# A change to a kernel

A Trainium2 kernel in raw Bass. Each change is traced through the code before it is run; then its result is given, and at the end why.

## The inputs

From the reference program:

~~~python
kernel_name = 'mk_conv_preact_d1_conv_nhwc768_r2_8650c2'
_drawn_inputs = setup_inputs
def setup_inputs(seed: int=0):
    np.random.seed(seed)
    _w = jnp.asarray
    def _rec_inputs():
        import jax
        import jax.numpy as jnp
        _gk = jax.random.key(seed)
        x = -0.0002221 + 1 * jax.random.normal(jax.random.fold_in(_gk, 1), (8, 32, 32, 384), jnp.float32)
        return x
    x = _rec_inputs()
    def _L0_conv_setup():
        import jax, jax.numpy as jnp
        import numpy as np
        DIM = 384
        NUM_BLOCKS = 4
        BLOCK = DIM // NUM_BLOCKS
        SCALE = 0.02
        def _block_mul(t, w):
            return jnp.einsum('...bd,bdk->...bk', t, w)
        key = jax.random.key(seed)
        ks = jax.random.split(key, 7)
        x = jax.random.normal(ks[0], (8, 32, 32, DIM), dtype=jnp.float32)
        w1 = SCALE * jax.random.normal(ks[1], (2, NUM_BLOCKS, BLOCK, BLOCK), dtype=jnp.float32)
        b1 = SCALE * jax.random.normal(ks[2], (2, NUM_BLOCKS, BLOCK), dtype=jnp.float32)
        w2 = SCALE * jax.random.normal(ks[3], (2, NUM_BLOCKS, BLOCK, BLOCK), dtype=jnp.float32)
        b2 = SCALE * jax.random.normal(ks[4], (2, NUM_BLOCKS, BLOCK), dtype=jnp.float32)
        lim = 1.0 / np.sqrt(DIM)
        bias_w = jax.random.uniform(ks[5], (DIM, DIM), minval=-lim, maxval=lim, dtype=jnp.float32)
        bias_b = jax.random.uniform(ks[6], (DIM,), minval=-lim, maxval=lim, dtype=jnp.float32)
        return {'x': x, 'w1': w1, 'b1': b1, 'w2': w2, 'b2': b2, 'bias_w': bias_w, 'bias_b': bias_b}
    _L0_conv_all = _L0_conv_setup()
    _L0_conv_in = {k: v for k, v in _L0_conv_all.items() if k in ('w1', 'b1', 'w2', 'b2', 'bias_w', 'bias_b')}
    del _L0_conv_all
    return {'x': x, 'L0_conv_w1': _L0_conv_in['w1'], 'L0_conv_b1': _L0_conv_in['b1'], 'L0_conv_w2': _L0_conv_in['w2'], 'L0_conv_b2': _L0_conv_in['b2'], 'L0_conv_bias_w': _L0_conv_in['bias_w'], 'L0_conv_bias_b': _L0_conv_in['bias_b']}
def setup_inputs(seed=0):
    import zlib
    import numpy as np
    out = dict(_drawn_inputs(seed))
    spreads = {}
    factors = {'L0_conv_b1': 8.0}
    for name, (base, spread) in spreads.items():
        noise = np.random.default_rng([zlib.crc32(name.encode()), seed]).standard_normal(out[name].shape)
        drawn = base * np.exp(spread * noise) if base else spread * noise
        out[name] = jnp.asarray(drawn.astype(out[name].dtype))
    for name, factor in factors.items():
        out[name] = (out[name] * factor).astype(out[name].dtype)
    return out
~~~

## The kernel

This version passes the check below. Parts that the changes do not touch are left out, as marked.

~~~python
import numpy as np
import concourse.bass as bass
from concourse import mybir
from contextlib import ExitStack
BATCHES, SIDE, CH = 8, 32, 384
BLOCKS, BC = 4, 96
GROUP = 12
TILES = 8
NT = 3
KT = NT + 1
PIX = SIDE * SIDE
GN_EPS = 1e-5
LOAD_PIECES = ((0, 0, 96, 0, 0, 0), (0, 96, 128, 0, 1, 0), (1, 0, 64, 0, 1, 32), (1, 64, 128, 1, 0, 0), (2, 0, 32, 1, 0, 64), (2, 32, 128, 1, 1, 0))
WIDE_PIECES = ((0, 0, 64, 0, 0, 0), (1, 0, 64, 0, 1, 32), (1, 64, 128, 1, 0, 0), (2, 64, 128, 1, 1, 32))
SMALL_PIECES = ((0, 64, 96, 0, 0, 64), (0, 96, 128, 0, 1, 0), (2, 0, 32, 1, 0, 64), (2, 32, 64, 1, 1, 0))
ROOT = float(np.sqrt(SIDE))
def by_unit(a):
    a = np.moveaxis(a, -3, -1)
    return np.stack([a[..., 0, :, :, :], np.roll(a[..., 1, :, :, :], 1, axis=-3)], axis=-4)
def fourier_tables():
    w = np.arange(SIDE)
    width = np.zeros((2, 4, SIDE, 2, 2, 2, 16))
# ... lines 23 to 95 left out
def group_tables():
    own = np.zeros((128, 128))
    block3 = np.zeros((128, 128))
    for a in range(128):
        for b in range(128):
            if a % 4 < 3 and b % 4 < 3 and (a // 4 * 3 + a % 4) // GROUP == (b // 4 * 3 + b % 4) // GROUP:
                own[a, b] = 1 / GROUP
            if a % 4 == 3 and b % 4 == 3 and a // 16 == b // 16:
                block3[a, b] = 1 / GROUP
    return own, block3
Y_SCALE = 64.0
H_SCALE = 32.0
P_SCALE = 8.0
Z_EVAC = 2.0 ** -7 / P_SCALE
H_EVAC = 1 / H_SCALE
G_EVAC = 2.0 ** -12
W_TOP = 8.0
TAB, TAB16 = {}, {}
TABW = TAB16W = 0
# ... lines 115 to 123 left out
    tab = np.zeros((128, TABW))
    tab16 = np.zeros((128, TAB16W))
    def put(name, a):
        table, place = (tab, TAB) if name in TAB else (tab16, TAB16)
        table[:a.shape[0], place[name][0]:place[name][1]] = a.reshape(a.shape[0], -1)
# ... lines 129 to 141 left out
    for tile, first, last, _, ri, _ in LOAD_PIECES:
# ... lines 143 to 155 left out
    tab = tab.astype(np.float32)
    high = tab16.astype(np.float16)
    low = (tab16 - high).astype(np.float16)
    return tab, np.stack([high, low], axis=1), marks.astype(np.float16)
def spectral_block_kernel(nc, x, w1, b1, b1h, w2, w2t, b2, bias_wt, bias_b, tab_d, tab16_d, marks_d, out):
# ... lines 161 to 163 left out
    ALU = mybir.AluOpType
    ACT = mybir.ActivationFunctionType
    AX = mybir.AxisListType
    ctx = ExitStack()
    with ctx:
        def sb(name, shape, dt=f32):
            return ctx.enter_context(nc.sbuf_tensor(name, shape, dt))
        def sem(name):
            return ctx.enter_context(nc.semaphore(name))
        x_sb = [sb(f"x_sb{p}", [128, TILES, CH]) for p in range(2)]
        yraw = sb("yraw", [128, NT, 2, 512])
# ... lines 175 to 180 left out
        o_sb = sb("o_sb", [128, TILES, CH])
        tab = sb("tab", [128, TABW])
        tab16 = sb("tab16", [128, 2, TAB16W], f16)
        w1R = sb("w1R", [128, 2, BLOCKS, 2, BC], f16)
# ... lines 185 to 204 left out
        std_t = sb("std_t", [128, NT])
        rstd = sb("rstd", [128, NT])
        newton = sb("newton", [128, NT])
        junk = sb("junk", [128, 768])
# ... lines 209 to 223 left out
        def view(buf, at, rows, *dims):
            n = int(np.prod(dims))
            names = "abcd"[:len(dims)]
            flat = buf[0:rows, at:at + n]
            return flat.rearrange(f"k ({' '.join(names)}) -> k {' '.join(names)}", **dict(zip(names, dims)))
# ... lines 229 to 237 left out
        psum = ctx.enter_context(nc.psum_tensor("bank", [128, 8, 512], f32))
        banks = [psum[:, i, :] for i in range(8)]
        y_bank = banks[0:2]
        b_bank = banks[2:5]
        c_bank = banks[5:8]
        def rho_bank(j, more):
            if j < 6:
                at = (2, 0 if more else 4)[j % 2]
                return psum[:, at:at + 2, :]
            return (b_bank[2] if more else c_bank[1], b_bank[0])[j - 6]
        def spec_bank(u):
            return (*c_bank, y_bank[0], *b_bank[0:2], *c_bank)[u]
        p1_bank = (y_bank[1], b_bank[2])
        EARLY = 3
        o_bank = [*b_bank, y_bank[1]]
        def g_bank(gi, more):
            return y_bank[gi] if gi < 2 and not more else c_bank[gi % 3]
        x_loaded = [[sem(f"x_loaded{p}{h}") for h in range(2)] for p in range(2)]
        width_in = sem("width_in")
        consts_in = sem("consts_in")
        tables_in = sem("tables_in")
        w1_in = sem("w1_in")
        b1_in = sem("b1_in")
        w2_in = sem("w2_in")
        bias_in = sem("bias_in")
        shift_in = sem("shift_in")
        b2_ready = sem("b2_ready")
        shift_ready = sem("shift_ready")
        added_ready = sem("added_ready")
        b1_high = sem("b1_high")
        shift_prod = sem("shift_prod")
        x_shifted = sem("x_shifted")
        y3_ready = sem("y3_ready")
        stored = [sem(f"stored{h}") for h in range(2)]
# ... lines 272 to 278 left out
        bias_ready = sem("bias_ready")
        peak_ready = sem("peak_ready")
        peak_reduced = sem("peak_reduced")
        s1_ready = sem("s1_ready")
        s2_ready = sem("s2_ready")
        prep = sem("prep")
        y_prod = sem("y_prod")
        y_raw = sem("y_raw")
        y_sq = sem("y_sq")
        dve_step = sem("dve_step")
        mean_prod = sem("mean_prod")
        var_prod = sem("var_prod")
        std_ready = sem("std_ready")
        yh_ready = sem("yh_ready")
        yl_ready = sem("yl_ready")
        z_prod, zh_ready, zl_ready = sem("z_prod"), sem("zh_ready"), sem("zl_ready")
        spec_prod = sem("spec_prod")
        b1_ready = sem("b1_ready")
        rh_ready, rl_ready = sem("rh_ready"), sem("rl_ready")
        rho_prod, rhoh_ready, rhol_ready = sem("rho_prod"), sem("rhoh_ready"), sem("rhol_ready")
        g_prod, gh_ready, gl_ready = sem("g_prod"), sem("gh_ready"), sem("gl_ready")
        o_prod = sem("o_prod")
        o_ready = sem("o_ready")
        SHORT_UNITS = (3, 7)
        Y_ITEMS = 2 * NT
        MEANS, MOMENTS, VAR_READ, CENTRED = 6, 19, 20, 27
        NSTEP = 27
        def T(name, rows=128):
            if name in TAB:
                return tab[0:rows, TAB[name][0]:TAB[name][1]]
            return tab16[0:rows, :, TAB16[name][0]:TAB16[name][1]]
        width = T("width").rearrange("k (a m) -> k a m", a=2)
# ... lines 311 to 319 left out
        def w1_loads():
            for q in range(3):
                for ri in range(2):
                    yield w1raw[q:128:4, 0:3, ri, :], w1[ri, 0:3].rearrange("b (i q) n -> q i b n", q=3)[q]
            for c in range(3):
                yield w1raw[32 * c:32 * c + 32, 3, :, :], w1[:, 3, :, :].rearrange("a (i c) n -> c i a n", c=3)[c]
        def b1_loads():
            yield b1raw[:, :, :], b1h.rearrange("(o h) n -> o h n", o=1).to_broadcast([128, 2, CH])
        def w2_loads():
            for tile, first, last, k, ri, ch in LOAD_PIECES:
                of = w2[ri].rearrange("(p k) c n -> k c p n", k=2)[k][ch:ch + last - first]
                yield w2raw[first:last, :, tile, :], of
                if ri:
                    of = w2[0].rearrange("(p k) c n -> k c p n", k=2)[k][ch:ch + last - first]
                    yield w2real[first:last, :, tile, :], of
            for ri in range(2):
                yield w2T[:, :, ri, :], w2t[ri].rearrange("b k n -> k b n")
            yield w2imag[:, :, :], w2[1].rearrange("b k n -> k b n")
        def shift_loads():
            yield b2rows[:, :], b2.rearrange("a b n -> a (b n)")
            yield b2col[:, :], b2[0].rearrange("b n -> n b")
            yield bias_all[:, :], bias_b.rearrange("(o n) -> o n", o=1).to_broadcast([128, CH])
        def bias_loads():
            for q in range(3):
                yield biasraw[q:128:4, :, :], bias_wt[0:288, :].rearrange("(b i q) n -> q i b n", q=3, b=3)[q]
            yield biasraw[3:128:4, :, :], bias_wt[288:384, :].rearrange("(i b) n -> i b n", b=3)
        N_W1, N_B1, N_W2, N_BIAS, N_SHIFT = (len(list(loads())) for loads in (w1_loads, b1_loads, w2_loads, bias_loads, shift_loads))
        N_ZERO = 6
        WIDTH_COLS = TAB["width"][1]
        def place(part, t):
            return (t + part) % 4
        def rho_columns(s, j):
            return rho[:, s, j // 3, j % 3, :, 16:80].rearrange("k t (a m) -> k a t m", a=2)
        def rho_sums(bank):
            return bank[:, :, 0:256].rearrange("k a (t m) -> k a t m", t=TILES)
        def rho_third(s, half, at):
            return rho[:, s, half, :, :, at:at + 12].rearrange("k b t m -> k (b t) m")
        def full_units(ct):
            one = yraw[:, ct, 0, 0:384]
            return bass.AP(one.tensor, one.offset, [one.ap[0], [640, 2], one.ap[1]])
        def block_columns(bank, blk):
            if blk < 3:
                return bank[:, 0:3 * BC].rearrange("p (q c i) -> p q c i", q=3, c=3)[:, :, blk, :]
            return bank[:, 3 * BC:CH]
        def rho_x(s, half, bank):
            pairs = [(rho[:, s, half, :, :, at:at + 4].rearrange("k a t m -> k (a t) m"), bank[:, of:of + 96].rearrange("k (t m) -> k t m", m=4))
                     for of, at in ((0, 12), (128, 76))]
            return pairs + [(rhoX[:, s, half, :, 12:14], bank[:, 256:352].rearrange("k (a c) -> k a c", a=3)[:, :, 0:2])]
# ... lines 368 to 372 left out
        def w2_form(rows, part, slot):
            return w2f[rows, :, part, BC * slot:BC * slot + BC].rearrange("k b (q i) -> k b i q", q=3)
        def w2_product(tile):
            bank, at = ((c_bank[0], 0), (c_bank[0], 2 * BC), (c_bank[1], 0))[tile]
            return bank[:, at:at + 2 * BC].rearrange("k (p n) -> k p n", p=2)
        def by_group(v):
            return v.rearrange("k b (i q) -> k b i q", q=3)
        def shift_columns(to, *of):
            def split(v, first, permuted):
                if permuted:
                    v = v.rearrange("k (c i q) -> k c i q", c=3, q=4)
                    return v[:, :, :, 0:3] if first else v[:, :, :, 3]
                if first:
                    return v[:, 0:3 * BC].rearrange("k (c i q) -> k c i q", c=3, q=3)
                return v[:, 3 * BC:CH].rearrange("k (i c) -> k c i", c=3)
            return [[split(to, first, True)] + [split(v, first, False) for v in of] for first in (True, False)]
        block = ctx.enter_context(nc.Block())
        @block.sync
        def _(sp):
            def load(b, p):
                for h in range(2):
                    sp.dma_start(x_sb[p][:, 4 * h:4 * h + 4, :].rearrange("p t c -> p (t c)"),
                                 x[b, :, h * 4 * CH:(h + 1) * 4 * CH]).then_inc(x_loaded[p][h], 16)
            sp.dma_start(tab[:, 0:WIDTH_COLS], tab_d[:, 0:WIDTH_COLS]).then_inc(width_in, 16)
            load(0, 0)
            sp.dma_start(b1small[:, :], b1.rearrange("a b n -> (a b) n")).then_inc(w1_in, 16)
            sp.wait_ge(w1_zeroed, 1)
            for dst, src in w1_loads():
                sp.dma_start(dst, src).then_inc(w1_in, 16)
            sp.dma_start(tab[:, WIDTH_COLS:TABW], tab_d[:, WIDTH_COLS:TABW]).then_inc(consts_in, 16)
            sp.wait_ge(zeroed, N_ZERO)
            with nc.allow_non_contiguous_dma(reason="one column of 96 per block"):
                for dst, src in w2_loads():
                    sp.dma_start(dst, src).then_inc(w2_in, 16)
            for dst, src in bias_loads():
                sp.dma_start(dst, src).then_inc(bias_in, 16)
            sp.dma_start(tab16[:, :, :], tab16_d).then_inc(tables_in, 16)
            for dst, src in b1_loads():
                sp.dma_start(dst, src).then_inc(b1_in, 16)
            with nc.allow_non_contiguous_dma(reason="one column of 96 per block"):
                for dst, src in shift_loads():
                    sp.dma_start(dst, src).then_inc(shift_in, 16)
            load(1, 1)
            def store(b, tiles=TILES // 2):
                for t in range(0, TILES, tiles):
                    sp.wait_ge(o_ready, 8 * b + 8 + t + tiles)
                    sp.dma_start(out[b, :, t * CH:(t + tiles) * CH],
                                 o_sb[:, t:t + tiles, :].rearrange("p t c -> p (t c)")).then_inc(stored[t // 4], 16)
            def block3_rows(b, p):
                for c in range(NT):
                    sp.wait_ge(yh_ready, NT * b + c + 1)
                    sp.wait_ge(yl_ready, NT * b + c + 1)
                    sp.dma_start(y[p][32 * c:32 * c + 32, :, NT, :, :].rearrange("k s a n -> k s (a n)"),
                                 y[p][3:128:4, :, c, :, :].rearrange("k s a n -> k s (a n)")).then_inc(y3_ready, 16)
            block3_rows(0, 0)
            for b in range(BATCHES - 2):
                block3_rows(b + 1, (b + 1) % 2)
                store(b)
                load(b + 2, b % 2)
            block3_rows(BATCHES - 1, 1)
            store(BATCHES - 2)
            store(BATCHES - 1, tiles=1)
            for h in range(2):
                sp.wait_ge(stored[h], 16 * BATCHES + 16 * TILES // 2)
        @block.tensor
        def _(pe):
            def mm(o, lhsT, rhs, start, stop, **kw):
                return nc.tensor.matmul(o, lhsT, rhs, start=start, stop=stop, **kw)
            def p1(b, p, m, first=False):
                h, ct = m // NT, m % NT
                if m >= 2 or not first:
                    pe.wait_ge(y_raw, Y_ITEMS * b + m - 1)
                if m == 0 and not first:
                    pe.wait_ge(o_ready, 8 * b)
                if m == 1 and not first:
                    pe.wait_ge(zh_ready, 9 * b)
                    pe.wait_ge(zl_ready, 9 * b)
                if ct == 0:
                    pe.wait_ge(x_loaded[p][h], (b - p) * 8 + 16)
                for i in range(4):
                    t = 4 * h + i
                    src = x_sb[p][:, t, 128 * ct:128 * ct + 128]
                    last = mm(p1_bank[m % 2][:, 128 * i:128 * i + 128], src, width[:, 0 if t == 0 else 1, :], True, True)
                last.then_inc(y_prod, 1)
            def group_mean(src, at):
                return mm(y_bank[0][:, at:at + NT], groups, src[:, :], True, True)
            def mean(b):
                pe.wait_ge(y_raw, Y_ITEMS * (b + 1))
                pe.wait_ge(dve_step, NSTEP * b + MEANS)
                group_mean(mean_in, 0).then_inc(mean_prod, 1)
            def variance(b):
                pe.wait_ge(dve_step, NSTEP * b + MOMENTS)
                group_mean(var_in, 8).then_inc(var_prod, 1)
            def mm3(o, S, W, start, stop, **kw):
                mm(o, S[0], W[0], start, False, **kw)
                mm(o, S[0], W[1], False, False, **kw)
                return mm(o, S[1], W[0], False, stop, **kw)
            def c1(b, p, first):
                pe.wait_ge(yh_ready, NT * b + 2)
                pe.wait_ge(yl_ready, NT * b + 2)
                if first:
                    pe.wait_ge(w1r_ready, 2)
                    pe.wait_ge(w1i_ready, 4)
                for u in range(9):
                    if first and u == 3:
                        shift_product()
                    if u == 6:
                        p3_half(b, 0, first)
                    if u == 4:
                        pe.wait_ge(yh_ready, NT * b + 3)
                        pe.wait_ge(yl_ready, NT * b + 3)
                        pe.wait_ge(y3_ready, 16 * NT * (b + 1))
                    if u < 3:
                        pe.wait_ge(o_ready, 8 * b + 5 + u)
                    else:
                        pe.wait_ge(zh_ready, 9 * b + u - 2)
                        pe.wait_ge(zl_ready, 9 * b + u - 2)
                    bank = b_bank[u % 3]
                    if u < 8:
                        half, t = u // 4, u % 4
                        for k in range(2):
                            blk = 2 * half + k
                            K = 128 if blk < 3 else BC
                            o = bank[:, 192 * k:192 * k + 192]
                            for part, w in ((0, w1R), (1, w1I)):
                                at = 128 * place(part, t)
                                S = [y[p][0:K, s, blk, part, at:at + 128] for s in range(2)]
                                W = [w[0:K, s, blk, :, :].rearrange("k a n -> k (a n)") for s in range(2)]
                                last = mm3(o, S, W, part == 0, part == 1)
                    else:
                        for blk in range(BLOCKS):
                            K = 128 if blk < 3 else BC
                            columns = [[y[p][0:K, s, blk, of, 480 - 384 * of:512 - 384 * of] for s in range(2)] for of in range(2)]
                            for part, of in ((0, 0), (0, 1), (1, 0), (1, 1)):
                                at = 64 * part + 32 * of
                                W = [w1R[0:K, s, blk, part, :] for s in range(2)]
                                last = mm3(bank[at:at + 32, 96 * blk:96 * blk + 96], columns[of], W, True, True)
                    last.then_inc(z_prod, 1)
            def shift_product():
                pe.wait_ge(shift_in, 16 * N_SHIFT)
                pe.wait_ge(b2_ready, BLOCKS)
                mm(c_bank[2][:, 0:CH], T("impulse", 2), b2rows[:, :], True, False, skip_group_check=True)
                for blk in range(BLOCKS):
                    last = mm(c_bank[2][:, BC * blk:BC * blk + BC], b2row0[:, blk, :], w2imag[:, blk, :], False, blk == BLOCKS - 1, skip_group_check=True)
                last.then_inc(shift_prod, 1)
            def p3_half(b, half, first):
                if half == 0:
# ... lines 520 to 525 left out
                    pe.wait_ge(gl_ready, 8 * b + 8)
                    pe.wait_ge(dve_step, NSTEP * b + VAR_READ)
                    pe.wait_ge(zh_ready, 9 * b + 4)
                    pe.wait_ge(zl_ready, 9 * b + 4)
                else:
                    pe.wait_ge(rl_ready, 9 * b + 2)
                    pe.wait_ge(zh_ready, 9 * b + 8)
# ... lines 533 to 544 left out
            def p3_last(b):
                pe.wait_ge(rl_ready, 9 * b + 3)
                pe.wait_ge(zh_ready, 9 * b + 9)
                pe.wait_ge(zl_ready, 9 * b + 9)
                both = b1rows[0:32, :, :].rearrange("k h (b a n) -> k (h b) a n", b=2, a=2)
                for ri in range(2):
                    mm(spec_bank(8)[64 * ri:64 * ri + 64, 0:CH], b1ones[0:32, 0:64], both[:, :, ri, :], True, False, skip_group_check=True)
                mm3(spec_bank(8)[:, 0:CH], [xf[:, s, :] for s in range(2)], [z[:, s, 8, :] for s in range(2)], False, True, skip_group_check=True).then_inc(spec_prod, 1)
# ... lines 553 to 619 left out
            def c2_rho(b, gi, more, first):
# ... lines 621 to 636 left out
                last.then_inc(g_prod, 1)
            def p6(b, tiles):
                for t in tiles:
                    if t >= 4:
                        pe.wait_ge(o_ready, 8 * b + 8 + t - 3)
                    pe.wait_ge(gh_ready, 8 * b + 8 + t + 1)
                    pe.wait_ge(gl_ready, 8 * b + 8 + t + 1)
                    bank, table = o_bank[t % 4][:, 0:CH], 0 if t == 0 else 1
                    mm(bank, inv[:, 0, table, :], g[:, 0, t, :], True, False)
                    mm(bank, inv[:, 1, table, :], g[:, 0, t, :], False, False)
                    mm(bank, inv_low[:, 0, table, :], g[:, 1, t, :], False, True).then_inc(o_prod, 1)
            def image(b, p, more=True, first=False):
                c1(b, p, first)
                for m in range(Y_ITEMS):
                    if more:
                        p1(b + 1, 1 - p, m)
                    if m == 0:
                        p3_half(b, 1, first)
                    if m == 2:
                        p3_last(b)
                    if not more and m > 2:
                        c2_bias(b, p, 0, more, first, cts=[m - 3])
                p4(b, p, more, first)
                pe.wait_ge(rhoh_ready, 8 * b + 7)
                pe.wait_ge(rhol_ready, 8 * b + 7)
                for gi in range(8):
                    if gi >= 3:
                        c2_bias(b, p, gi, more, first)
                    if gi == 7:
                        p6(b, range(EARLY))
                    c2_rho(b, gi, more, first)
                    if gi == 1 and more:
                        mean(b + 1)
                    if gi == 3 and more:
                        variance(b + 1)
                p6(b, range(EARLY, TILES))
            pe.wait_ge(width_in, 16)
            for m in range(Y_ITEMS):
                p1(0, 0, m, first=True)
# ... lines 676 to 691 left out
        def _(pool):
            def all_peak(own, over_all):
                nc.gpsimd.partition_all_reduce(over_all, own, 128, bass.bass_isa.ReduceOp.max).then_inc(peak_reduced, 1)
# ... lines 695 to 702 left out
            def add_map(b):
                tiles = x_sb[b % 2]
                pool.wait_ge(y_prod, Y_ITEMS * (b + 1))
                nc.gpsimd.tensor_tensor(tiles[:, 0, :], tiles[:, 0, :], added[:, 0, :], ALU.add).then_inc(x_shifted, 1)
                for t in range(1, TILES):
                    nc.gpsimd.tensor_tensor(tiles[:, t, :], tiles[:, t, :], added[:, 1, :], ALU.add).then_inc(x_shifted, 1)
            pool.wait_ge(added_ready, 2)
            pool.wait_ge(shift_ready, 2)
            for b in range(BATCHES):
                pool.wait_ge(dve_step, NSTEP * min(b + 2, BATCHES))
                add_map(b)
        @block.scalar
        def _(act):
            def y_copy(b, m):
                h, ct = m // NT, m % NT
                act.wait_ge(y_prod, Y_ITEMS * b + m + 1)
                nc.scalar.activation(yraw[:, ct, :, :].rearrange("k a (m t) -> k (a m) t", t=TILES)[:, :, 4 * h:4 * h + 4],
                                     p1_bank[m % 2][:, :].rearrange("k (t m) -> k m t", t=4), ACT.Copy).then_inc(y_raw, 1)
            def square(b, ct):
                act.wait_ge(y_raw, Y_ITEMS * b + NT + ct + 1)
                columns = yraw[:, ct, :, :].rearrange("k a m -> k (a m)")
                if ct:
                    act.wait_ge(y_sq, 2 * NT * b + 2 * ct)
                nc.scalar.activation(junk[:, 0:768].rearrange("k (a m) -> k a m", m=384), full_units(ct),
                                     ACT.Square, accum_out=sumsq[:, 0, ct:ct + 1]).then_inc(y_sq, 1)
                act.wait_ge(y_sq, 2 * NT * b + 2 * ct + 1)
                nc.scalar.activation(junk[:, 0:192].rearrange("k (a m) -> k a m", m=96), columns[:, 384:640].rearrange("k (a m) -> k a m", m=128)[:, :, 0:96],
                                     ACT.Square, accum_out=sumsq[:, 1, ct:ct + 1]).then_inc(y_sq, 1)
            def std(b):
                act.wait_ge(dve_step, NSTEP * b + VAR_READ)
                nc.scalar.activation(std_t[:, :], var[:, :], ACT.Sqrt).then_inc(std_ready, 1)
            def y_high(b, p, ct):
                act.wait_ge(dve_step, NSTEP * b + CENTRED)
                nc.scalar.activation(y[p][:, 0, ct, :, :], yraw[:, ct, :, :], ACT.Copy, scale=rstd[:, ct:ct + 1]).then_inc(yh_ready, 1)
            def g_high(b, gi, more):
                act.wait_ge(g_prod, 8 * b + gi + 1)
                nc.scalar.activation(g[:, 0, gi, :], g_bank(gi, more)[:, 0:CH], ACT.Copy, scale=G_EVAC).then_inc(gh_ready, 1)
            def r_high(b, u):
                rows = BC if u in SHORT_UNITS else 128
                act.wait_ge(spec_prod, 9 * b + u + 1)
                nc.scalar.activation(r[0:rows, 0, u, :], spec_bank(u)[0:rows, 0:CH], ACT.Relu).then_inc(rh_ready, 1)
            def weight_high(dst, src, scale, ready):
                nc.scalar.activation(dst[0], src, ACT.Copy, scale=scale).then_inc(ready, 1)
            def image(b, p, more=True, first=False):
                for u in range(9):
                    act.wait_ge(z_prod, 9 * b + u + 1)
                    nc.scalar.activation(z[:, 0, u, :], b_bank[u % 3][:, 0:CH], ACT.Copy, scale=Z_EVAC).then_inc(zh_ready, 1)
                    for v in {5: (0, 1), 6: (2,), 7: (3,)}.get(u, ()):
                        r_high(b, v)
                for m in range(Y_ITEMS):
                    if more:
                        y_copy(b + 1, m)
                    for u in {0: (4,), 1: (5, 6), 2: (7,), 3: (8,)}.get(m, ()):
                        r_high(b, u)
                    if first and m == 1:
                        act.wait_ge(s2_ready, 1)
                        weight_high(*bias_parts, bias_ready)
                    if first and m == 3:
                        weight_high(*w2_parts, w2_ready)
                for j in range(8):
                    act.wait_ge(rho_prod, 8 * b + j + 1)
                    bank = rho_bank(j, more)
                    if j < 6:
                        nc.scalar.activation(rho_columns(0, j), rho_sums(bank), ACT.Copy, scale=H_EVAC).then_inc(rhoh_ready, 1)
                        if j % 3 == 2:
                            act.wait_ge(rhoh_ready, 8 * b + j + 1)
                            nc.scalar.activation(rho_third(0, j // 3, 0), rho_third(0, j // 3, 64), ACT.Copy)
                    else:
                        for to, of in rho_x(0, j - 6, bank):
                            last = nc.scalar.activation(to, of, ACT.Copy, scale=H_EVAC)
                        last.then_inc(rhoh_ready, 1)
                if more:
                    square(b + 1, 0)
                    square(b + 1, 1)
                g_high(b, 0, more)
                if more:
                    square(b + 1, 2)
                g_high(b, 1, more)
                g_high(b, 2, more)
                if more:
                    std(b + 1)
                g_high(b, 3, more)
                for gi in range(4, 7):
                    if more:
                        y_high(b + 1, 1 - p, gi - 4)
                    g_high(b, gi, more)
                g_high(b, 7, more)
            act.wait_ge(zeroed, N_ZERO)
            nc.scalar.activation(std_t[:, :], sumsq[:, 0, :], ACT.Sqrt).then_inc(gh_ready, 8)
            for m in range(Y_ITEMS):
                y_copy(0, m)
            for ct in range(NT):
                square(0, ct)
            act.wait_ge(consts_in, 16)
            act.wait_ge(w2_in, 16 * N_W2)
            for slot, tile, rows in W2_SLOTS:
                nc.scalar.activation(w2_form(rows, 0, slot), by_group(w2raw[rows, :, tile, :]), ACT.Copy, scale=sign[rows, tile:tile + 1]).then_inc(w2_forms, 1)
            std(0)
            for s in range(2):
                act.wait_ge(w1r_ready, s + 1)
                nc.scalar.activation(w1I[:, s, :, 1, :], w1R[:, s, :, 0, :], ACT.Copy).then_inc(w1i_ready, 1)
                nc.scalar.activation(w1I[:, s, :, 0, :], w1R[:, s, :, 1, :], ACT.Copy, scale=-1.0).then_inc(w1i_ready, 1)
            for ct in range(NT):
                y_high(0, 0, ct)
            act.wait_ge(shift_in, 16 * N_SHIFT)
            for blk in range(BLOCKS):
                nc.scalar.activation(b2row0[:, blk, :], T("row0", BC), ACT.Copy, scale=b2col[:, blk:blk + 1]).then_inc(b2_ready, 1)
            act.wait_ge(b1_in, 16 * N_B1)
            act.wait_ge(s1_ready, 1)
            nc.scalar.activation(b1signed[:, :, :], b1raw[:, :, :], ACT.Copy, scale=s1half[:, :]).then_inc(b1_high, 1)
            act.wait_ge(b1_high, 1)
            nc.scalar.activation(b1signed[:, :, :], b1signed[:, :, :], ACT.Copy, scale=coef[:, 4:5]).then_inc(b1_high, 1)
            image(0, 0, first=True)
            for b in range(1, BATCHES - 1):
                image(b, b % 2)
            image(BATCHES - 1, 1, more=False)
        @block.vector
        def _(dve):
            def stat(b, k):
                dve.wait_ge(dve_step, NSTEP * b + k)
            def step(ins):
                ins.then_inc(dve_step, 1)
            def xcols():
                return yraw[:, :, :, :].rearrange("k c a (e m) -> k c (a e) m", m=128)[:, :, 3:5, 96:128]
            constb = const.rearrange("k (o a m) -> k o a m", o=1, a=2).to_broadcast([128, NT, 2, 32])
            def bc(a):
                return a[:, 0:NT].rearrange("k (c o m) -> k c o m", o=1, m=1).to_broadcast([128, NT, 2, 32])
            def low(out, value, factor, high):
                return nc.vector.scalar_tensor_tensor(out=out, in0=value, scalar=factor, in1=high, op0=ALU.mult, op1=ALU.subtract)
            def shared(b, k, src, out):
                stat(b, k)
                step(nc.vector.tensor_scalar(src[:, NT:NT + 1], src[:, NT:NT + 1], fourth[:, 0:1], None, ALU.mult))
                stat(b, k + 1)
                step(nc.vector.scalar_tensor_tensor(out=out[:, :], in0=src[:, 0:NT], scalar=fourth[:, 1:2],
                                                    in1=src[:, NT:NT + 1].to_broadcast([128, NT]), op0=ALU.mult, op1=ALU.add))
            def channel_means(b):
                dve.wait_ge(y_raw, Y_ITEMS * (b + 1))
                step(nc.vector.tensor_tensor(xs1[:, :, :, :], xcols(), constb, ALU.mult))
                stat(b, 1)
                step(nc.vector.tensor_reduce(mc[:, 0:NT], xs1[:, :, :, :], AX.XY, ALU.add))
                stat(b, 2)
                step(nc.vector.tensor_scalar(mc[:, 0:NT], mc[:, 0:NT], 1.0 / PIX, None, ALU.mult))
                stat(b, 3)
                step(nc.vector.tensor_reduce(mc[:, NT:NT + 1], mc[:, 0:NT], AX.X, ALU.add))
                shared(b, 4, mc, mean_in)
                step(nc.vector.tensor_tensor(xs1[:, :, :, :], bc(mc), constb, ALU.mult))
                stat(b, 7)
                step(nc.vector.tensor_tensor(xs1[:, :, :, :], xcols(), xs1[:, :, :, :], ALU.subtract))
                stat(b, 8)
                step(nc.vector.tensor_tensor(xs2[:, :, :, :], xs1[:, :, :, :], xs1[:, :, :, :], ALU.mult))
                stat(b, 9)
                step(nc.vector.tensor_reduce(sX[:, :], xs2[:, :, :, :], AX.XY, ALU.add))
            def moments(b):
                stat(b, 10)
                dve.wait_ge(y_sq, 2 * NT * (b + 1))
                step(nc.vector.scalar_tensor_tensor(out=sX[:, :], in0=sumsq[:, 0, :], scalar=2.0, in1=sX[:, :], op0=ALU.mult, op1=ALU.add))
                dve.wait_ge(mean_prod, b + 1)
                step(nc.vector.tensor_copy(mg[:, :], y_bank[0][:, 0:NT]))
                stat(b, 11)
                step(nc.vector.scalar_tensor_tensor(out=sX[:, :], in0=sumsq[:, 1, :], scalar=2.0, in1=sX[:, :], op0=ALU.mult, op1=ALU.add))
                stat(b, 13)
                step(nc.vector.tensor_tensor(dev[:, :], mc[:, 0:NT], mg[:, :], ALU.subtract))
                stat(b, 14)
                step(nc.vector.tensor_tensor(dev[:, :], dev[:, :], dev[:, :], ALU.mult))
                stat(b, 15)
                step(nc.vector.scalar_tensor_tensor(out=qv[:, 0:NT], in0=sX[:, :], scalar=1.0 / PIX, in1=dev[:, :], op0=ALU.mult, op1=ALU.add))
                stat(b, 16)
                step(nc.vector.tensor_reduce(qv[:, NT:NT + 1], qv[:, 0:NT], AX.X, ALU.add))
                shared(b, 17, qv, var_in)
            def scales(b):
                dve.wait_ge(var_prod, b + 1)
                step(nc.vector.tensor_scalar(var[:, :], y_bank[0][:, 8:8 + NT], GN_EPS, None, ALU.add))
                dve.wait_ge(std_ready, b + 1)
                step(nc.vector.reciprocal(rstd[:, :], std_t[:, :]))
                stat(b, 21)
                step(nc.vector.tensor_tensor(newton[:, :], rstd[:, :], rstd[:, :], ALU.mult))
                stat(b, 22)
                step(nc.vector.tensor_tensor(newton[:, :], newton[:, :], var[:, :], ALU.mult))
                stat(b, 23)
                step(nc.vector.tensor_scalar(newton[:, :], newton[:, :], -0.5, 1.5, ALU.mult, ALU.add))
                stat(b, 24)
                step(nc.vector.scalar_tensor_tensor(out=rstd[:, :], in0=rstd[:, :], scalar=Y_SCALE, in1=newton[:, :], op0=ALU.mult, op1=ALU.mult))
                step(nc.vector.tensor_tensor(xs1[:, :, :, :], bc(mg), constb, ALU.mult))
                stat(b, 26)
                step(nc.vector.tensor_tensor(xcols(), xcols(), xs1[:, :, :, :], ALU.subtract))
            def y_low(b, p, ct):
                dve.wait_ge(dve_step, NSTEP * b + CENTRED)
                dve.wait_ge(yh_ready, NT * b + ct + 1)
                flat = "k a m -> k (a m)"
                low(y[p][:, 1, ct, :, :].rearrange(flat), yraw[:, ct, :, :].rearrange(flat), rstd[:, ct:ct + 1],
                    y[p][:, 0, ct, :, :].rearrange(flat)).then_inc(yl_ready, 1)
            def r_low(b, u):
                rows = BC if u in SHORT_UNITS else 128
                dve.wait_ge(spec_prod, 9 * b + u + 1)
                dve.wait_ge(rh_ready, 9 * b + u + 1)
                nc.vector.scalar_tensor_tensor(out=r[0:rows, 1, u, :], in0=spec_bank(u)[0:rows, 0:CH], scalar=0.0, in1=r[0:rows, 0, u, :],
                                               op0=ALU.max, op1=ALU.subtract).then_inc(rl_ready, 1)
            def g_low(b, gi, more):
                dve.wait_ge(g_prod, 8 * b + gi + 1)
                dve.wait_ge(gh_ready, 8 * b + 8 + gi + 1)
                nc.vector.scalar_tensor_tensor(out=g[:, 1, gi, :], in0=g[:, 0, gi, :], scalar=-1 / G_EVAC, in1=g_bank(gi, more)[:, 0:CH],
                                               op0=ALU.mult, op1=ALU.add).then_inc(gl_ready, 1)
            def add_x(b, p, t):
                dve.wait_ge(o_prod, 8 * b + t + 1)
                dve.wait_ge(x_shifted, TILES * b + t + 1)
                if t % 4 == 0:
                    dve.wait_ge(stored[t // 4], 16 * b + 16)
                nc.vector.scalar_tensor_tensor(out=o_sb[:, t, :].rearrange("k (p q) -> k p q", q=4),
                                               in0=o_bank[t % 4][:, 0:CH].rearrange("k (q p) -> k p q", q=4), scalar=unscale[:, :],
                                               in1=x_sb[p][:, t, :].rearrange("k (p q) -> k p q", q=4),
                                               op0=ALU.mult, op1=ALU.add).then_inc(o_ready, 1)
            def image(b, p, more=True, first=False):
                for u in range(9):
                    dve.wait_ge(z_prod, 9 * b + u + 1)
                    dve.wait_ge(zh_ready, 9 * b + u + 1)
                    low(z[:, 1, u, :], b_bank[u % 3][:, 0:CH], Z_EVAC, z[:, 0, u, :]).then_inc(zl_ready, 1)
                    if first and u == 1:
                        largest_weight()
                    if first and u == 3:
                        split_b1()
                        shift_row0()
                    for v in {5: (0, 1), 6: (2,), 7: (3,)}.get(u, ()):
                        r_low(b, v)
                    if first and u == 5:
                        second_scales()
                for u in range(4, 9):
                    r_low(b, u)
                    if first and u == 6:
                        bias_low(*bias_parts, bias_ready)
                if first:
                    weight_low(*w2_parts, w2_ready)
                for j in range(8):
                    dve.wait_ge(rho_prod, 8 * b + j + 1)
                    dve.wait_ge(rhoh_ready, 8 * b + j + 1)
                    bank = rho_bank(j, more)
                    if j < 6:
                        low(rho_columns(1, j)[:, 0], rho_sums(bank)[:, 0], H_EVAC, rho_columns(0, j)[:, 0])
                        low(rho_columns(1, j)[:, 1, :, 0:28], rho_sums(bank)[:, 1, :, 0:28], H_EVAC, rho_columns(0, j)[:, 1, :, 0:28]).then_inc(rhol_ready, 1)
                        if j % 3 == 2:
                            dve.wait_ge(rhol_ready, 8 * b + j + 1)
                            nc.vector.tensor_copy(rho_third(1, j // 3, 0), rho_third(1, j // 3, 64))
                    else:
                        for (to, of), (high, _) in zip(rho_x(1, j - 6, bank), rho_x(0, j - 6, bank)):
                            last = low(to, of, H_EVAC, high)
                        last.then_inc(rhol_ready, 1)
                if more:
                    channel_means(b + 1)
                g_low(b, 0, more)
                if more:
                    moments(b + 1)
                g_low(b, 1, more)
                g_low(b, 2, more)
                if more:
                    scales(b + 1)
                g_low(b, 3, more)
                for gi in range(4, 7):
                    if more:
                        y_low(b + 1, 1 - p, gi - 4)
                    g_low(b, gi, more)
                for t in range(EARLY):
                    add_x(b, p, t)
                g_low(b, 7, more)
                for t in range(EARLY, TILES):
                    add_x(b, p, t)
# ... lines 967 to 979 left out
            def do(ins):
                steps[0] += 1
                ins.then_inc(prep, 1)
                dve.wait_ge(prep, steps[0])
            def scale_of(k, peaks, out):
                dve.wait_ge(peak_reduced, k + 1)
                do(nc.vector.tensor_reduce(power[:, k:k + 1], peaks, AX.X, ALU.max))
                do(nc.vector.tensor_scalar(power[:, k:k + 1], power[:, k:k + 1], 2.0 ** -60, None, ALU.max))
                bits = power[:, k:k + 1].bitcast(i32)
                do(nc.vector.tensor_scalar(bits, bits, 0x7F800000, None, ALU.bitwise_and))
                do(nc.vector.reciprocal(out, power[:, k:k + 1]))
                do(nc.vector.tensor_scalar(out, out, W_TOP, None, ALU.mult))
            def first_scale():
                dve.wait_ge(zeroed, N_ZERO)
                dve.wait_ge(consts_in, 16)
                dve.wait_ge(w1_in, 16 * (N_W1 + 1))
                do(nc.vector.tensor_reduce(extreme[:, 0:1], w1raw[:, :, :, :], AX.XYZ, ALU.max, apply_absolute_value=True))
                do(nc.vector.tensor_reduce(extreme[0:2 * BLOCKS, 1:2], b1small[:, :], AX.X, ALU.max, apply_absolute_value=True))
                nc.vector.tensor_tensor(extreme[:, 0:2], extreme[:, 0:2], coef[:, 0:2], ALU.mult).then_inc(peak_ready, 1)
                scale_of(0, peaks1[:, :], s1[:, :])
                do(nc.vector.tensor_scalar(s1half[:, :], s1[:, :], 0.5, None, ALU.mult))
                nc.vector.tensor_tensor(s1odd[:, :], s1half[:, :], coef[:, 5:6], ALU.mult).then_inc(s1_ready, 1)
            def split_b1():
                dve.wait_ge(b1_high, 2)
                nc.vector.scalar_tensor_tensor(out=b1rows[:, :, :].rearrange("k a n -> k (a n)"), in0=b1raw[:, :, :].rearrange("k a n -> k (a n)"),
                                               scalar=s1odd[:, :], in1=b1signed[:, :, :].rearrange("k a n -> k (a n)"), op0=ALU.mult, op1=ALU.add).then_inc(b1_ready, 1)
            def weight_low(dst, src, scale, ready):
                dve.wait_ge(ready, 1)
                low(dst[1], src, scale, dst[0]).then_inc(ready, 1)
            def bias_low(dst, src, scale, ready):
                dve.wait_ge(ready, 1)
                for ct in range(NT):
                    low(dst[1][:, ct], src[:, ct], scale, dst[0][:, ct]).then_inc(ready, 1)
            def second_forms():
                dve.wait_ge(w2_prod, 1)
                for slot, tile, rows in W2_SLOTS:
                    for half in range(2):
                        nc.vector.scalar_tensor_tensor(out=w2_form(rows, 1, slot)[:, half], in0=by_group(w2_product(tile)[rows])[:, half], scalar=sign[rows, tile:tile + 1],
                                                       in1=by_group(w2real[rows, :, tile, :])[:, half], op0=ALU.mult, op1=ALU.add).then_inc(w2_forms, 1)
            def shift_row0():
                dve.wait_ge(shift_prod, 1)
                for to, of, product in shift_columns(added[:, 0, :], bias_all[:, :], c_bank[2][:, 0:CH]):
                    nc.vector.tensor_tensor(to, of, product, ALU.add).then_inc(shift_ready, 1)
            def largest_bias():
                dve.wait_ge(bias_in, 16 * N_BIAS)
                do(nc.vector.tensor_reduce(extreme[:, 3:4], biasraw[:, :, :], AX.XY, ALU.max, apply_absolute_value=True))
                do(nc.vector.tensor_scalar(extreme[:, 3:4], extreme[:, 3:4], s1[:, :], None, ALU.mult))
            def largest_weight():
                dve.wait_ge(w2_forms, 12)
                do(nc.vector.tensor_reduce(extreme[:, 2:3], w2f[:, :, :, :], AX.XYZ, ALU.max, apply_absolute_value=True))
                nc.vector.tensor_tensor(extreme[:, 2:4], extreme[:, 2:4], coef[:, 2:4], ALU.mult).then_inc(peak_ready, 1)
            def second_scales():
                scale_of(1, peaks2[:, :], s2[:, :])
                do(nc.vector.scalar_tensor_tensor(out=s12h[:, :], in0=s1[:, :], scalar=0.5, in1=s2[:, :], op0=ALU.mult, op1=ALU.mult))
                do(nc.vector.tensor_scalar(sbias[:, :], s12h[:, :], 1 / Y_SCALE, None, ALU.mult))
                do(nc.vector.reciprocal(unscale[:, :], s12h[:, :]))
                nc.vector.tensor_scalar(unscale[:, :], unscale[:, :], 1 / (G_EVAC * H_SCALE), None, ALU.mult).then_inc(s2_ready, 1)
            first_scale()
            channel_means(0)
            (w1_high, _), w1_src, w1_scale = w1_parts
            nc.vector.tensor_scalar(w1_high, w1_src, w1_scale, None, ALU.mult).then_inc(w1r_ready, 1)
            moments(0)
            weight_low(*w1_parts, w1r_ready)
            scales(0)
            largest_bias()
            for ct in range(NT):
                y_low(0, 0, ct)
            second_forms()
            image(0, 0, first=True)
            for b in range(1, BATCHES - 1):
                image(b, b % 2)
            image(BATCHES - 1, 1, more=False)
def rows_of_tiles():
    return np.array([[h for q in (2 * t, 2 * t + 1) for h in ((0, SIDE // 2) if q == 0 else (q, SIDE - q))] for t in range(TILES)])
def kernel(x, L0_conv_w1, L0_conv_b1, L0_conv_w2, L0_conv_b2, L0_conv_bias_w, L0_conv_bias_b):
    import concourse.bacc as bacc
    from concourse.bass_utils import run_bass_kernel_spmd
    rows = rows_of_tiles()
    x = np.asarray(x)
    order = np.array([[96 * ct + 3 * i + q if q < 3 else 288 + 3 * i + ct for i in range(32) for q in range(4)] for ct in range(3)]).ravel()
    xt = x[:, rows.T][..., order]
    xt = np.ascontiguousarray(xt.transpose(0, 1, 3, 2, 4)).reshape(BATCHES, 128, TILES * CH)
    w1, w2, b1, b2 = (np.asarray(a) for a in (L0_conv_w1, L0_conv_w2, L0_conv_b1, L0_conv_b2))
    tab, tab16, marks = constants()
    given = {
        "x": xt, "w1": w1, "b1": b1, "b1h": np.ascontiguousarray(b1.transpose(1, 0, 2)).reshape(2, CH),
        "w2": w2, "w2t": np.ascontiguousarray(w2.transpose(0, 1, 3, 2)), "b2": b2,
        "bias_wt": np.ascontiguousarray(np.asarray(L0_conv_bias_w).T[:, order]), "bias_b": np.asarray(L0_conv_bias_b),
        "tab": tab, "tab16": tab16, "marks": marks,
    }
    nc = bacc.Bacc("TRN2", target_bir_lowering=False, num_devices=1)
    arrays, args = {}, []
    for name, a in given.items():
        arrays[f"in_{name}"] = a
        args.append(nc.dram_tensor(f"in_{name}", a.shape, mybir.dt.from_np(a.dtype), kind="ExternalInput").ap())
    args.append(nc.dram_tensor("out_0", (BATCHES, 128, TILES * CH), mybir.dt.float32, kind="ExternalOutput").ap())
# ... lines 1076 to 1084 left out
~~~

## The check

Each version is built for the chip and then run in the instruction-level simulator with its race detector on. The run must end, and the outputs must be finite and agree with the reference within bounds. A version can fail by a data race, a semaphore race, a deadlock, NaN or inf, wrong values, a read of memory that it has not written, or a refusal by the build. The simulator fills memory that was never written with NaN and refuses most reads of bytes that still belong to an earlier tile.

## Change 1, to the kernel above

~~~diff
--- before.py
+++ after.py
@@ -253,6 +253,7 @@
         def g_bank(gi, more):
             return y_bank[gi] if gi < 2 and not more else c_bank[gi % 3]
         x_loaded = [[sem(f"x_loaded{p}{h}") for h in range(2)] for p in range(2)]
+        x0_loaded = [sem(f"x0_loaded{q}") for q in range(4)]
         width_in = sem("width_in")
         consts_in = sem("consts_in")
         tables_in = sem("tables_in")
@@ -393,8 +394,9 @@
                 for h in range(2):
                     sp.dma_start(x_sb[p][:, 4 * h:4 * h + 4, :].rearrange("p t c -> p (t c)"),
                                  x[b, :, h * 4 * CH:(h + 1) * 4 * CH]).then_inc(x_loaded[p][h], 16)
-            sp.dma_start(tab[:, 0:WIDTH_COLS], tab_d[:, 0:WIDTH_COLS]).then_inc(width_in, 16)
-            load(0, 0)
+            for q in range(4):
+                sp.dma_start(x_sb[0][:, 2 * q:2 * q + 2, :].rearrange("p t c -> p (t c)"),
+                             x[0, :, q * 2 * CH:(q + 1) * 2 * CH]).then_inc(x0_loaded[q], 16)
             sp.dma_start(b1small[:, :], b1.rearrange("a b n -> (a b) n")).then_inc(w1_in, 16)
             sp.wait_ge(w1_zeroed, 1)
             for dst, src in w1_loads():
@@ -447,10 +449,12 @@
                 if m == 1 and not first:
                     pe.wait_ge(zh_ready, 9 * b)
                     pe.wait_ge(zl_ready, 9 * b)
-                if ct == 0:
-                    pe.wait_ge(x_loaded[p][h], (b - p) * 8 + 16)
+                if ct == 0 and not first:
+                    pe.wait_ge(x_loaded[p][h], (b - p) * 8 + 16 * p)
                 for i in range(4):
                     t = 4 * h + i
+                    if first and ct == 0 and i % 2 == 0:
+                        pe.wait_ge(x0_loaded[t // 2], 16)
                     src = x_sb[p][:, t, 128 * ct:128 * ct + 128]
                     last = mm(p1_bank[m % 2][:, 128 * i:128 * i + 128], src, width[:, 0 if t == 0 else 1, :], True, True)
                 last.then_inc(y_prod, 1)
@@ -787,6 +791,7 @@
                         y_high(b + 1, 1 - p, gi - 4)
                     g_high(b, gi, more)
                 g_high(b, 7, more)
+            nc.scalar.dma_start(tab[:, 0:WIDTH_COLS], tab_d[:, 0:WIDTH_COLS]).then_inc(width_in, 16)
             act.wait_ge(zeroed, N_ZERO)
             nc.scalar.activation(std_t[:, :], sumsq[:, 0, :], ACT.Sqrt).then_inc(gh_ready, 8)
             for m in range(Y_ITEMS):
@@ -802,8 +807,9 @@
                 act.wait_ge(w1r_ready, s + 1)
                 nc.scalar.activation(w1I[:, s, :, 1, :], w1R[:, s, :, 0, :], ACT.Copy).then_inc(w1i_ready, 1)
                 nc.scalar.activation(w1I[:, s, :, 0, :], w1R[:, s, :, 1, :], ACT.Copy, scale=-1.0).then_inc(w1i_ready, 1)
-            for ct in range(NT):
-                y_high(0, 0, ct)
+            y_high(0, 0, 0)
+            act.wait_ge(yh_ready, 2)
+            y_high(0, 0, 2)
             act.wait_ge(shift_in, 16 * N_SHIFT)
             for blk in range(BLOCKS):
                 nc.scalar.activation(b2row0[:, blk, :], T("row0", BC), ACT.Copy, scale=b2col[:, blk:blk + 1]).then_inc(b2_ready, 1)
@@ -1041,9 +1047,12 @@
             moments(0)
             weight_low(*w1_parts, w1r_ready)
             scales(0)
-            largest_bias()
+            dve.wait_ge(dve_step, CENTRED)
+            nc.vector.tensor_scalar(y[0][:, 0, 1, :, :], yraw[:, 1, :, :], rstd[:, 1:2], None, ALU.mult).then_inc(yh_ready, 1)
+            dve.wait_ge(yh_ready, 2)
             for ct in range(NT):
                 y_low(0, 0, ct)
+            largest_bias()
             second_forms()
             image(0, 0, first=True)
             for b in range(1, BATCHES - 1):
~~~

### Trace

**Step 1. The diff, hunk by hunk.**
- Hunk 1 adds four semaphores, `x0_loaded[0..3]`.
- Hunk 2 (SP) removes the `width_in` DMA and `load(0, 0)`. It adds four DMAs of two tiles each into `x_sb[0]`, each on its own semaphore.
- Hunk 3 (PE, `p1`) changes the `x_loaded` target to `(b - p) * 8 + 16 * p` and skips that wait when `first`. It adds waits on `x0_loaded[t // 2]`.
- Hunk 4 (ACT) issues the `tab[:, 0:WIDTH_COLS]` load from the scalar queue.
- Hunk 5 (ACT) replaces the three `y_high(0, 0, ct)` by ct 0, a wait for `yh_ready` 2, then ct 2.
- Hunk 6 (DVE) writes `y[0][:, 0, 1]` by `tensor_scalar`, increments `yh_ready`, waits for 2, and moves `largest_bias()` behind the `y_low` calls.

**Step 2. Do the four DMAs cover image 0?** q=0 writes tiles 0 and 1 from columns 0 to 2·CH. q=1 writes tiles 2 and 3, and q=3 writes tiles 6 and 7 from 6·CH to 8·CH. Source and destination both have 768 elements per partition. Each quarter has its own semaphore, so a count of 16 means that quarter has fully landed, as the Trainium skill's DMA page asks for transfers in flight together.

**Step 3. Does PE wait for each tile before reading it?** With `first`, m=0 has h=0, ct=0: i=0 waits for `x0_loaded[0]` and i=2 has t=2 and waits for `x0_loaded[1]`. m=1 and m=2 read the same tiles later on the same queue. m=3 has h=1: t=4 waits for index 2, t=6 for index 3. m=5 needs nothing more. Pool reads `x_sb[0]` only after `y_prod` reaches 6, which follows all these waits. `add_x` also waits on `x_shifted`. The first image's reads are covered.

**Step 4. Do the later `x_loaded` targets match?** Parity 0 now gets its first increment from `load(2, 0)`. Image 2: 2·8 + 0 = 16, one load. Image 4: 32, two loads. Image 6: 48, three loads. Parity 1: image 1 gives 0 + 16 = 16, image 3 gives 16 + 16 = 32, and image 7 gives 48 + 16 = 64, with four loads. The removed load and the new formula agree, and each half has one DMA in flight at a time because `load(b + 2)` follows `store(b)`.

**Step 5. Is the width load sound from ACT?** A DMA from the scalar queue is HWDGE, with no cast or transpose. It increments `width_in` by 16, and PE runs `pe.wait_ge(width_in, 16)` before its first `p1`. The columns are disjoint from `tab[:, WIDTH_COLS:TABW]`, which has `consts_in`. It stands before the `zeroed` wait on ACT, so nothing holds it back. The zeroing instructions are left out of the print, so whether any touches `tab` is not shown.

**Step 6. Is the new DVE instruction legal, with its inputs ready?** `yraw[:, 1, :, :]` and `y[0][:, 0, 1, :, :]` have the same shape, both in SBUF, with `rstd[:, 1:2]` as a [P, 1] scalar. `dve.wait_ge(dve_step, CENTRED)` is 27, the last step of `scales(0)`, which covers the Newton write of `rstd` and the subtraction into `xcols()`. The output is the same product that ACT made, and `y_low` takes its residue from the stored high part. Values hold.

**Step 7. Can the crossed waits lock?** ACT reaches `y_high(0, 0, 0)` after `std(0)` and both `w1r_ready` values, which DVE gives before `scales(0)` needs `std_ready`. Both engines then wait only for `dve_step` 27. ACT gives one `yh_ready` increment, DVE gives another, neither behind the other, so 2 is reached. ACT then gives the third, and `y_low(0, 0, 2)` waits for 3. No cycle arises.

**Step 8. Which increment takes `yh_ready` from 0 to 1?** ACT's ct 0 activation and DVE's ct 1 `tensor_scalar` both start once `dve_step` is 27. No wait orders one against the other. Either may finish first, so the value 1 can mean ct 0 or ct 1.

Waits for 2 need both increments, and the third cannot come early because of `act.wait_ge(yh_ready, 2)`. That closes `c1`'s `pe.wait_ge(yh_ready, NT * b + 2)` and DVE's own wait. Waits for 3 close as well.

**Step 9. Does anyone wait for 1?** `y_low(0, 0, 0)` does, but it stands behind `dve.wait_ge(yh_ready, 2)` on DVE. SP does too: `block3_rows(0, 0)` with c=0 runs `sp.wait_ge(yh_ready, NT * b + c + 1)`, that is 1. SP is not behind any wait for 2 at that point. Its preceding waits are `w1_zeroed` and `zeroed`, and `load(1, 1)` only issues. So the SP wait can be released by ACT's increment or by DVE's, on different engines and unordered. In the passing code ACT alone raised this semaphore, so 1 always meant ct 0.

**Step 10. Is the data nonetheless protected?** The next SP line waits for `yl_ready` 1, which comes from `y_low(0, 0, 0)`, issued after DVE saw `yh_ready` 2. So when the DMA reads `y[0][3:128:4, :, 0]`, the ct 0 high and low parts are written. There is no memory race and no wrong value. The ambiguity of the first wait remains: different increments can meet it, which the check counts by itself.

**Step 11. The moved `largest_bias()`.** It waits for `bias_in` and writes `extreme[:, 3:4]` through `do`, which waits on `prep` after each instruction. `largest_weight()`, which reads `extreme[:, 2:4]`, comes at u == 1 of `image(0, 0)`, after it. `first_scale` used columns 0 and 1 earlier. The order holds.

**Step 12. Later images.** For b=1, `yh_ready` 4, 5 and 6 all come from ACT's `y_high`, so those waits have one source. The defect is confined to image 0.

**Step 13. Weighing.** Loads, counts, operand legality, progress and values all close. The one finding is SP's wait for `yh_ready` 1, reachable by unordered increments from ACT and DVE. It is present on every schedule as a matter of ordering, though harmless to the bytes thanks to `yl_ready`. The expected first failure is a report of a semaphore race on `yh_ready`. The remaining doubt is whether the detector excuses a wait whose data is protected by the next one.

Verdict before the run: it fails with a semaphore race (chance of passing: 25 in 100).

### Result

The version failed with a semaphore race.

~~~text
SemaphoreRace: SP (I-93) waits for semaphore $145 yh_ready >= 1, which can be met by DVE (I-10493) (incremented it to 1) and also by Activation (I-9532) (incremented it to 2): on hardware the wait may pass after either.
~~~

## Trying a fix

Steps 8 and 9 found this fault: SP (I-93), at `sp.wait_ge(yh_ready, NT * b + c + 1)`, wants 1, while DVE (I-10493) and Activation (I-9532) raised `yh_ready` to 1 and 2 unordered. One engine must own the count; ordering the two writes would serialise them.

~~~diff
--- before.py
+++ after.py
@@ -736,7 +736,7 @@
                 act.wait_ge(dve_step, NSTEP * b + VAR_READ)
                 nc.scalar.activation(std_t[:, :], var[:, :], ACT.Sqrt).then_inc(std_ready, 1)
-            def y_high(b, p, ct):
+            def y_high(b, p, ct, count=1):
                 act.wait_ge(dve_step, NSTEP * b + CENTRED)
-                nc.scalar.activation(y[p][:, 0, ct, :, :], yraw[:, ct, :, :], ACT.Copy, scale=rstd[:, ct:ct + 1]).then_inc(yh_ready, 1)
+                nc.scalar.activation(y[p][:, 0, ct, :, :], yraw[:, ct, :, :], ACT.Copy, scale=rstd[:, ct:ct + 1]).then_inc(yh_ready, count)
             def g_high(b, gi, more):
                 act.wait_ge(g_prod, 8 * b + gi + 1)
@@ -808,6 +808,5 @@
                 nc.scalar.activation(w1I[:, s, :, 1, :], w1R[:, s, :, 0, :], ACT.Copy).then_inc(w1i_ready, 1)
                 nc.scalar.activation(w1I[:, s, :, 0, :], w1R[:, s, :, 1, :], ACT.Copy, scale=-1.0).then_inc(w1i_ready, 1)
-            y_high(0, 0, 0)
-            act.wait_ge(yh_ready, 2)
+            y_high(0, 0, 0, count=2)
             y_high(0, 0, 2)
             act.wait_ge(shift_in, 16 * N_SHIFT)
@@ -1049,6 +1048,5 @@
             scales(0)
             dve.wait_ge(dve_step, CENTRED)
-            nc.vector.tensor_scalar(y[0][:, 0, 1, :, :], yraw[:, 1, :, :], rstd[:, 1:2], None, ALU.mult).then_inc(yh_ready, 1)
-            dve.wait_ge(yh_ready, 2)
+            do(nc.vector.tensor_scalar(y[0][:, 0, 1, :, :], yraw[:, 1, :, :], rstd[:, 1:2], None, ALU.mult))
             for ct in range(NT):
                 y_low(0, 0, ct)
~~~

Activation alone now raises `yh_ready`: by 2, then 1, so image 0 still ends at 3. DVE completes its `tensor_scalar` through `prep` before `y_low`. PE and SP also wait for `yl_ready` 2, which covers ct 1's high part. The risks are that an unprinted reader relies on `yh_ready` 2 alone, and a fault elsewhere in the change that the early stop hid. Both look small beside the closed ordering. Chance of passing: 86 in 100.

The patched version passed the check.

The run confirms that a single incrementing engine clears the report; the patched version was not run on a chip. It cures the fault and lets ACT's ct 2 start without waiting for ct 1. It gives up `yh_ready` 2 as a sign of ct 1 in image 0, which rests on `yl_ready` 2. "One engine must own the count" is too strong: `dve.wait_ge(yh_ready, 1)` before DVE's product would also order the increments.

## Why change 1 failed

The message gives the rule: a wait that either of two unordered increments can meet may pass after either. An increment that the wait did not count is safe when it is ordered after the wait or after the increments that were counted. Before the change ACT alone raised `yh_ready`, in order ct 0, 1, 2.

On a chip the failing version's bytes were likely safe (not run), by the `yl_ready` wait of step 10.

The trace in hindsight. The deciding steps are 8 and 9, which hold. The counts recompute: `x_loaded` targets 16, 32, 48 for images 2, 4, 6, and 16, 32, 48, 64 for images 1, 3, 5, 7. Step 5 named the left-out zeroing as not shown. The result settles step 13's doubt: a following wait on `yl_ready` does not excuse the ambiguous one. Step 10's claim that the bytes are protected rests on the code and was not run on a chip. The patched version leans on the same `yl_ready` wait for ct 1, but there no wait on `yh_ready` has two unordered sources.

To carry over. When part of a job moves to another engine but keeps incrementing the same semaphore, check every engine's wait for each intermediate value, not only the waits for the full count. A later wait that protects the data does not make the ambiguous one acceptable to this check.
